# Leaky-ReLU handling of the score banks on ScalarE, VectorE and TensorE, and the starting values of several semaphores

A Trainium2 kernel in raw Bass, reviewed for correctness before it was run.

## The reference

~~~python
import numpy as np
import jax
import jax.numpy as jnp
def _softmax(x, axis=-1):
    return jax.nn.softmax(x, axis=axis)
def _gelu(x):
    return jax.nn.gelu(x, approximate=True)
def _silu(x):
    return jax.nn.silu(x)
def _sigmoid(x):
    return jax.nn.sigmoid(x)
def _layernorm(x, axis=-1, eps=1e-05):
    m = jnp.mean(x, axis=axis, keepdims=True)
    v = jnp.var(x, axis=axis, keepdims=True)
    return (x - m) / jnp.sqrt(v + eps)
def _scatter_add(tgt, idx, src, axis=0):
    return tgt.at[idx].add(src)
def _segment_sum(src, seg, n):
    return jax.ops.segment_sum(src, seg, n)
kernel_name = 'mk_adj_resnorm_d1_adj_r2_1f7e69'
def setup_inputs(seed: int=0):
    np.random.seed(seed)
    _w = jnp.asarray
    def _rec_inputs():
        import jax
        import jax.numpy as jnp
        _gk = jax.random.key(seed)
        x = -0.0001071 + 1.001 * jax.random.normal(jax.random.fold_in(_gk, 1), (8, 1500, 64), jnp.float32)
        _w = (1.0 + jnp.arange(1500, dtype=jnp.float32)) ** (-0.5)
        _w = _w / _w.mean()
        _pij = jnp.clip(0.0106667 * _w[:, None] * _w[None, :], 0.0, 1.0)
        _a = jax.random.uniform(jax.random.fold_in(_gk, 2), (8, 1500, 1500)) < _pij
        _af = _a.astype(jnp.float32)
        adj = _af
        return (x, adj)
    x, adj = _rec_inputs()
    def _L0_gnn_setup():
        import jax, jax.numpy as jnp
        import numpy as np
        B, N, F = (2, 1500, 64)
        H, OUT, ATT = (4, 16, 16)
        DENSITY = 0.01
        key = jax.random.key(seed)
        ks = jax.random.split(key, 6)
        h = jax.random.normal(ks[0], (B, N, F), dtype=jnp.float32)
        a = (jax.random.uniform(ks[1], (B, N, N)) < DENSITY).astype(jnp.float32)
        glorot = lambda k, shape: jax.random.uniform(k, shape, jnp.float32, -1.0, 1.0) * jnp.sqrt(6.0 / (shape[-2] + shape[-1]))
        kernel = glorot(ks[2], (H, F, OUT))
        attention_kernel = glorot(ks[3], (H, F, ATT))
        attention_kernel_2 = glorot(ks[4], (H, F, ATT))
        bias = jax.random.normal(ks[5], (1, 1, H, OUT), dtype=jnp.float32) * 0.01
        return {'h': h, 'a': a, 'kernel': kernel, 'attention_kernel': attention_kernel, 'attention_kernel_2': attention_kernel_2, 'bias': bias}
    _L0_gnn_all = _L0_gnn_setup()
    _L0_gnn_in = {k: v for k, v in _L0_gnn_all.items() if k in ('kernel', 'attention_kernel', 'attention_kernel_2', 'bias')}
    del _L0_gnn_all
    return {'x': x, 'adj': adj, 'L0_gnn_kernel': _L0_gnn_in['kernel'], 'L0_gnn_attention_kernel': _L0_gnn_in['attention_kernel'], 'L0_gnn_attention_kernel_2': _L0_gnn_in['attention_kernel_2'], 'L0_gnn_bias': _L0_gnn_in['bias']}
def reference(x, adj, L0_gnn_kernel, L0_gnn_attention_kernel, L0_gnn_attention_kernel_2, L0_gnn_bias):
    import jax
    import jax.numpy as jnp
    def _L0_gnn_ref(h, a, kernel, attention_kernel, attention_kernel_2, bias):
        import jax, jax.numpy as jnp
        import numpy as np
        B, N, F = (2, 1500, 64)
        H, OUT, ATT = (4, 16, 16)
        DENSITY = 0.01
        feats = jnp.einsum('bnf,hfo->bhno', h, kernel)
        f_self = jnp.einsum('bnf,hfd->hbnd', h, attention_kernel)
        f_other = jnp.einsum('bnf,hfd->hbdn', h, attention_kernel_2)
        a_h = a[None]
        scores = jnp.einsum('hbnd,hbdm->hbnm', f_self, f_other)
        masked = a_h * scores
        masked = jnp.where(masked >= 0, masked, 0.2 * masked)
        masked = masked / jnp.sqrt(jnp.float32(ATT))
        masked = masked + jnp.where(a_h == 0, jnp.float32(-1000000000.0), jnp.float32(0.0))
        attn = jax.nn.softmax(masked, axis=-1)
        attn = attn * jnp.where(a_h == 0, jnp.float32(0.0), jnp.float32(1.0))
        attn = jnp.transpose(attn, (1, 0, 2, 3))
        node_features = jnp.einsum('bhnm,bhmo->bhno', attn, feats)
        node_features = node_features + jnp.transpose(bias, (0, 2, 1, 3))
        node_features = jax.nn.relu(node_features)
        node_features = jnp.transpose(node_features, (0, 2, 1, 3))
        return node_features.reshape(-1, N, H * OUT)
    x = _layernorm(x + _L0_gnn_ref(x, adj, L0_gnn_kernel, L0_gnn_attention_kernel, L0_gnn_attention_kernel_2, L0_gnn_bias), axis=-1)
    return x
_drawn_inputs = setup_inputs
def setup_inputs(seed=0):
    import zlib
    import numpy as np
    out = dict(_drawn_inputs(seed))
    spreads = {}
    factors = {'L0_gnn_bias': 7.56}
    for name, (base, spread) in spreads.items():
        noise = np.random.default_rng([zlib.crc32(name.encode()), seed]).standard_normal(out[name].shape)
        drawn = base * np.exp(spread * noise) if base else spread * noise
        out[name] = jnp.asarray(drawn.astype(out[name].dtype))
    for name, factor in factors.items():
        out[name] = (out[name] * factor).astype(out[name].dtype)
    return out
~~~

## The kernel before

This version passed the check below.

~~~python
from contextlib import ExitStack
import concourse.bass as bass
from concourse import mybir
F32 = mybir.dt.float32
BF16 = mybir.dt.bfloat16
I32 = mybir.dt.int32
ALU = mybir.AluOpType
ACT = mybir.ActivationFunctionType
AX_X = mybir.AxisListType.X
P = 128
B, N, F, H, D = 8, 1500, 64, 4, 16
T = 125
NT = N // T
SJ = 4
W = SJ * T
NS = NT // SJ
NPAD = 1536
PAIRS = 2 * NT
QB = NS * PAIRS
HF = H * D
OW = 32
BIG = 2.0 ** 100
GAIN = 4.0
SCALE = 0.05
EPS = 1e-5
SELF_PART = (0, 0, 1, 1, 0, 2)
OTHER_PART = (0, 1, 0, 1, 2, 0)
KR = D * len(SELF_PART)
SAFE = 60.0
ROOT_STEPS = 3
NEWTON = NS + 2 + 3 * ROOT_STEPS
CONSTS = 12
STACK_DMAS = 2 * H * len(SELF_PART)
PREP_ROUNDS = 8
PREP_AT = range(4, 4 + 2 * PREP_ROUNDS, 2)
OUT_AT = [PAIRS * (s + 1) + 4 for s in range(NS - 1)]
FINISH_AFTER = (2, 6, 7, 8, 9, 10, 11, 12, 18)
ROUNDS = PREP_ROUNDS + NS
def gat_layer(nc, x, adj, w_feat, w_self, w_other, bias, out):
    with ExitStack() as ctx:
        def sb(name, shape, dt):
            return ctx.enter_context(nc.sbuf_tensor(name, shape, dt))
        def sem(name):
            return ctx.enter_context(nc.semaphore(name))
        w_proj = sb("w_proj", [F, 2 * HF], F32)
        w_val = sb("w_val", [F, HF], F32)
        bias_rep = sb("bias_rep", [P, HF], F32)
        ident = sb("ident", [P, P], F32)
        head_sum = sb("head_sum", [P, 2 * H], F32)
        x_sb = [sb(f"x_sb{p}", [P, NT, F], F32) for p in range(2)]
        xT = sb("xT", [F, N], F32)
        proj = sb("proj", [P, N], F32)
        rest = sb("rest", [P, N], F32)
        parts = [sb(f"part{k}", [P, N], BF16) for k in range(3)]
        self_st = [sb(f"self_st{p}", [KR, H, N], BF16) for p in range(2)]
        other_st = [sb(f"other_st{p}", [KR, H, NPAD], BF16) for p in range(2)]
        vals = [sb(f"vals{p}", [P, NT, H, OW], F32) for p in range(2)]
        stage = sb("stage", [P, SJ, N], F32)
        am1 = [sb(f"am1_{k}", [P, SJ, NPAD], BF16) for k in range(2)]
        shift = sb("shift", [P, H, NT, T], BF16)
        probs = sb("probs", [P, 3, H, W], F32)
        relu_dve = sb("relu_dve", [P, 2, W], F32)
        relu_act = sb("relu_act", [P, 2, W], F32)
        o_sb = sb("o_sb", [P, W], F32)
        den = sb("den", [P, SJ * H], F32)
        rden = sb("rden", [P, SJ * H], F32)
        ob = sb("ob", [P, SJ, HF], F32)
        yb = sb("yb", [P, SJ, HF], F32)
        sq = sb("sq", [P, SJ, HF], F32)
        mean = sb("mean", [P, SJ], F32)
        cent = [sb(f"cent{p}", [P, NT, HF], F32) for p in range(2)]
        var = sb("var", [P, NT], F32)
        rstd = sb("rstd", [P, NT], F32)
        nwt = sb("nwt", [P, NT], F32)
        z = ctx.enter_context(nc.psum_tensor("z", [P, 6, 512], F32))
        numer = ctx.enter_context(nc.psum_tensor("numer", [P, 512], F32))
        misc = ctx.enter_context(nc.psum_tensor("misc", [P, 512], F32))
        weights_in = sem("weights_in")
        x_in = sem("x_in")
        stage_in = [sem(f"stage_in{j}") for j in range(SJ)]
        stage_free = sem("stage_free")
        consts = sem("consts")
        misc_full = sem("misc_full")
        misc_free = sem("misc_free")
        splits = sem("splits")
        stacks_in = sem("stacks_in")
        scored = sem("scored")
        half = sem("half")
        added = sem("added")
        leaky_act = sem("leaky_act")
        leaky_dve = sem("leaky_dve")
        masked = sem("masked")
        expd = sem("expd")
        pv_done = sem("pv_done")
        numer_free = sem("numer_free")
        resid = sem("resid")
        squared = sem("squared")
        epi = sem("epi")
        mean_ready = sem("mean_ready")
        centered = sem("centered")
        newton = sem("newton")
        rstd_ready = sem("rstd_ready")
        normed = sem("normed")
        shift_ready = sem("shift_ready")
        am1_init = sem("am1_init")
        gate_pe = sem("gate_pe")
        gate_pool = sem("gate_pool")
        stored = [sem(f"stored{p}") for p in range(2)]
        block = ctx.enter_context(nc.Block())
        def at(i, par, per, n):
            return i * (2 * per) + (par * per + n)
        NEXT = lambda i, par: 2 * i + 1 if par == 0 else (2 * i + 2) % B
        @block.sync
        def _(sp):
            def load_x(b, buf):
                sp.dma_start(x_sb[buf][0:T, :, :],
                             x[b, :, :].rearrange("(j p) f -> p j f", p=T)).then_inc(x_in, 16)
            def load_adj(b, tile, j):
                sp.dma_start(stage[0:T, j, :], adj[b, tile * T:(tile + 1) * T, :]).then_inc(stage_in[j], 16)
            def stack(buf):
                for g in range(len(SELF_PART)):
                    for h in range(H):
                        rows = slice(g * D, (g + 1) * D)
                        sp.dma_start(self_st[buf][rows, h, :],
                                     parts[SELF_PART[g]][h * D:(h + 1) * D, :]).then_inc(stacks_in, 16)
                        sp.dma_start(other_st[buf][rows, h, 0:N],
                                     parts[OTHER_PART[g]][HF + h * D:HF + (h + 1) * D, :]).then_inc(stacks_in, 16)
            load_x(0, 0)
            sp.dma_start(w_proj[:, 0:HF].rearrange("f (h d) -> f h d", h=H),
                         w_self.rearrange("h f d -> f h d")).then_inc(weights_in, 16)
            sp.dma_start(w_proj[:, HF:2 * HF].rearrange("f (h d) -> f h d", h=H),
                         w_other.rearrange("h f d -> f h d")).then_inc(weights_in, 16)
            sp.dma_start(w_val[:, :].rearrange("f (h d) -> f h d", h=H),
                         w_feat.rearrange("h f d -> f h d")).then_inc(weights_in, 16)
            sp.dma_start(bias_rep[:, :],
                         bias.rearrange("a b h d -> (a b) (h d)").broadcast_to([P, HF])).then_inc(weights_in, 16)
            for j in range(SJ):
                load_adj(0, j, j)
            sp.wait_ge(splits, 5)
            sp.wait_ge(consts, CONSTS)
            stack(0)
            with sp.Fori(0, B // 2) as i:
                for par in range(2):
                    sp.wait_ge(resid, at(i, par, NS, 0))
                    load_x(NEXT(i, par), 1 - par)
                    for st in range(NS):
                        last = st == NS - 1
                        for j in range(SJ):
                            sp.wait_ge(stage_free, at(i, par, NT, st * SJ + j + SJ + 1))
                            load_adj(NEXT(i, par) if last else 2 * i + par, j if last else (st + 1) * SJ + j, j)
                        if st == 1:
                            sp.wait_ge(splits, at(i, par, 5, 10))
                            stack(1 - par)
                    sp.wait_ge(normed, at(i, par, 1, 1))
                    sp.dma_start(out[2 * i + par, :, :].rearrange("(j p) f -> p j f", p=T),
                                 cent[par][0:T, :, :]).then_inc(stored[par], 16)
            for p in range(2):
                sp.wait_ge(stored[p], 16 * (B // 2))
            sp.wait_ge(stacks_in, 16 * STACK_DMAS * (B + 1))
        @block.gpsimd
        def _(pool):
            pool.sem_inc(stage_free, SJ)
            pool.memset(ident[:, :], 0.0).then_inc(consts, 1)
            pool.memset(head_sum[:, :], 1.0).then_inc(consts, 1)
            pool.memset(shift[:, :, :, :], 0.0).then_inc(consts, 1)
            for p in range(2):
                pool.memset(vals[p][:, :, :, :], 0.0).then_inc(consts, 1)
                pool.memset(other_st[p][:, :, N:NPAD], 0.0).then_inc(consts, 1)
            pool.wait_ge(consts, 7)
            pool.affine_select(out=ident[:, :], in_=ident[:, :], compare_op=ALU.not_equal, fill=1.0, base=0,
                               pattern=[[-1, P]], channel_multiplier=1).then_inc(consts, 1)
            pool.affine_select(out=head_sum[:, :], in_=head_sum[:, :], compare_op=ALU.is_ge, fill=0.0, base=0,
                               pattern=[[-D, 2 * H]], channel_multiplier=1).then_inc(consts, 1)
            for p in range(2):
                pool.memset(vals[p][:, :, :, D:D + 1], 1.0).then_inc(consts, 1)
            pool.wait_ge(consts, 11)
            pool.affine_select(out=head_sum[:, :], in_=head_sum[:, :], compare_op=ALU.is_ge, fill=0.0, base=D - 1,
                               pattern=[[D, 2 * H]], channel_multiplier=-1).then_inc(consts, 1)
            pool.affine_select(out=shift[:, :, :, :].rearrange("p h j n -> p (h j) n"),
                               in_=shift[:, :, :, :].rearrange("p h j n -> p (h j) n"),
                               compare_op=ALU.not_equal, fill=BIG, base=0, pattern=[[0, H * NT], [-1, T]],
                               channel_multiplier=1).then_inc(shift_ready, 1)
            pool.memset(am1[0][:, :, :], 1.0).then_inc(am1_init, 1)
            pool.memset(am1[1][:, :, :], 1.0).then_inc(am1_init, 1)
            pool.wait_ge(am1_init, 2)
            def convert(buf, j):
                pool.sem_inc(gate_pool, 1)
                pool.tensor_scalar(am1[buf][0:T, j, 0:N], stage[0:T, j, :], -1.0, 1.0,
                                   ALU.add, ALU.mult).then_inc(stage_free, 1)
            def split(done):
                pool.sem_inc(gate_pool, 1)
                pool.tensor_scalar(parts[0][:, :], proj[:, :], 1.0, 0.0, ALU.mult, ALU.add).then_inc(splits, 1)
                pool.wait_ge(splits, done + 1)
                pool.tensor_tensor(rest[:, :], proj[:, :], parts[0][:, :], ALU.subtract).then_inc(splits, 1)
                pool.wait_ge(splits, done + 2)
                pool.sem_inc(gate_pool, 1)
                pool.tensor_scalar(parts[1][:, :], rest[:, :], 1.0, 0.0, ALU.mult, ALU.add).then_inc(splits, 1)
                pool.wait_ge(splits, done + 3)
                pool.tensor_tensor(rest[:, :], rest[:, :], parts[1][:, :], ALU.subtract).then_inc(splits, 1)
                pool.wait_ge(splits, done + 4)
                pool.sem_inc(gate_pool, 1)
                pool.tensor_scalar(parts[2][:, :], rest[:, :], 1.0, 0.0, ALU.mult, ALU.add).then_inc(splits, 1)
            def center(i, par, st):
                rows = cent[par][0:T, st * SJ:(st + 1) * SJ, :]
                pool.wait_ge(mean_ready, at(i, par, NS, st + 1))
                if st == 0:
                    pool.wait_ge(stored[par], 16 * i)
                pool.tensor_tensor(rows, yb[0:T, :, :],
                                   mean[0:T, :].unsqueeze(2).broadcast_to([T, SJ, HF]),
                                   ALU.subtract).then_inc(centered, 1)
                pool.wait_ge(centered, at(i, par, NS, st + 1))
                pool.tensor_tensor(sq[0:T, :, :], rows, rows, ALU.mult).then_inc(squared, 1)
            pool.wait_ge(misc_free, 1 + 6)
            split(0)
            for j in range(SJ):
                pool.wait_ge(stage_in[j], 16)
                convert(0, j)
            with pool.Fori(0, B // 2) as i:
                for par in range(2):
                    for st in range(NS):
                        pool.wait_ge(masked, at(i, par, QB, st * PAIRS))
                        for j in range(SJ):
                            pool.wait_ge(stage_in[j], at(i, par, 16 * NS, 16 * (st + 2)))
                            convert((par * NS + st + 1) % 2, j)
                        if st == 0:
                            pool.wait_ge(misc_free, at(i, par, ROUNDS, PREP_ROUNDS + 1 + 6))
                            pool.wait_ge(stacks_in, at(i, par, 16 * STACK_DMAS, 16 * STACK_DMAS))
                            split(at(i, par, 5, 5))
                        else:
                            center(i, par, st - 1)
                    center(i, par, NS - 1)
                    pool.wait_ge(rstd_ready, at(i, par, 1, 1))
                    pool.tensor_tensor(cent[par][0:T, :, :], cent[par][0:T, :, :],
                                       rstd[0:T, :].unsqueeze(2).broadcast_to([T, NT, HF]),
                                       ALU.mult).then_inc(normed, 1)
        @block.tensor
        def _(pe):
            pe.wait_ge(consts, CONSTS)
            pe.wait_ge(weights_in, 64)
            def xT_round(buf, r, n):
                pe.wait_ge(misc_free, n)
                pe.sem_inc(gate_pe, 1)
                for k in range(SJ):
                    m = nc.tensor.transpose(misc[0:F, k * T:(k + 1) * T], x_sb[buf][0:T, r * SJ + k, :],
                                            ident[0:T, 0:T])
                m.then_inc(misc_full, 1)
            def proj_round(r, n):
                pe.wait_ge(misc_free, n)
                nc.tensor.matmul(misc[:, 0:W], w_proj[:, :], xT[:, r * W:(r + 1) * W],
                                 start=True, stop=True).then_inc(misc_full, 1)
            def vals_round(r, n):
                pe.wait_ge(misc_free, n)
                for c in range(8 * r, min(8 * r + 8, NT)):
                    m = nc.tensor.matmul(misc[0:T, (c - 8 * r) * HF:(c - 8 * r + 1) * HF], xT[:, c * T:(c + 1) * T],
                                         w_val[:, :], start=True, stop=True)
                m.then_inc(misc_full, 1)
            def prep_round(buf, r, n):
                if r < 3:
                    xT_round(buf, r, n)
                elif r < 6:
                    proj_round(r - 3, n)
                else:
                    vals_round(r - 6, n)
            def out_round(n):
                pe.wait_ge(misc_free, n)
                for j in range(SJ):
                    m = nc.tensor.transpose(misc[0:T, j * P:(j + 1) * P], o_sb[:, j * T:(j + 1) * T], ident[:, :])
                m.then_inc(misc_full, 1)
            pe.wait_ge(x_in, 16)
            for r in range(PREP_ROUNDS):
                prep_round(0, r, r + 1)
            def scores(q, par):
                st, c, g = q // PAIRS, (q // 2) % NT, q % 2
                for k in range(2):
                    h = 2 * g + k
                    m = nc.tensor.matmul(z[:, 2 * (q % 3) + k, 0:W], other_st[par][0:KR, h, c * T:c * T + P],
                                         self_st[par][0:KR, h, st * W:(st + 1) * W], start=True, stop=False,
                                         skip_group_check=True)
                m.then_inc(scored, 1)
            def masks(q, par):
                st, c, g = q // PAIRS, (q // 2) % NT, q % 2
                if g == 0:
                    nc.tensor.matmul(z[:, 2 * (q % 3), 0:W], other_st[par][0:KR, 0, c * T:c * T + P],
                                     self_st[par][0:KR, 0, st * W:(st + 1) * W], start=False, stop=True,
                                     skip_group_check=True)
                for k in range(2):
                    for j in range(SJ):
                        m = nc.tensor.matmul(z[:, 2 * (q % 3) + k, j * T:(j + 1) * T],
                                             am1[(par * NS + st) % 2][:, j, c * T:c * T + P],
                                             shift[:, 2 * g + k, st * SJ + j, :], start=False, stop=True,
                                             skip_group_check=True)
                m.then_inc(masked, 1)
            def values(c, par, slot):
                for h in range(H):
                    m = nc.tensor.matmul(numer[h * OW:(h + 1) * OW, 0:W], vals[par][0:T, c, h, :],
                                         probs[0:T, slot, h, :], start=c == 0, stop=c == NT - 1,
                                         skip_group_check=True)
                m.then_inc(pv_done, 1)
            pe.wait_ge(shift_ready, 1)
            with pe.Fori(0, B // 2) as i:
                for par in range(2):
                    pe.wait_ge(stacks_in, at(i, par, 16 * STACK_DMAS, 16 * STACK_DMAS))
                    prep, epilogues = 0, 0
                    for q in range(2):
                        pe.wait_ge(expd, at(i, par, QB, q + 1))
                        scores(q, par)
                    for q in range(QB):
                        st, c, g = q // PAIRS, (q // 2) % NT, q % 2
                        if q % PAIRS == 0:
                            pe.wait_ge(stage_free, at(i, par, NT, SJ + SJ * (st + 1)))
                        pe.wait_ge(leaky_act, at(i, par, QB, q + 1))
                        pe.wait_ge(leaky_dve, at(i, par, QB, q + 1))
                        if g:
                            pe.wait_ge(added, at(i, par, NS * NT, q // 2 + 1))
                        masks(q, par)
                        if q + 2 < QB:
                            pe.wait_ge(expd, at(i, par, QB, q + 3))
                            scores(q + 2, par)
                        if g == 1 and q > 1:
                            t = q // 2 - 1
                            pe.wait_ge(expd, at(i, par, QB, q + 2))
                            if t % NT == 0:
                                pe.wait_ge(numer_free, at(i, par, NS, t // NT + 1))
                            values(t % NT, par, t % 3)
                        if q in PREP_AT:
                            if prep == 0:
                                pe.wait_ge(x_in, at(i, par, 16, 32))
                            prep_round(1 - par, prep, at(i, par, ROUNDS, PREP_ROUNDS + prep + epilogues + 1))
                            prep += 1
                        if q in OUT_AT:
                            pe.wait_ge(numer_free, at(i, par, NS, epilogues + 2))
                            out_round(at(i, par, ROUNDS, PREP_ROUNDS + prep + epilogues + 1))
                            epilogues += 1
                    pe.wait_ge(expd, at(i, par, QB, QB + 3))
                    values(NT - 1, par, (NS * NT - 1) % 3)
                    pe.wait_ge(numer_free, at(i, par, NS, NS + 1))
                    out_round(at(i, par, ROUNDS, PREP_ROUNDS + ROUNDS))
        @block.scalar
        def _(act):
            act.sem_inc(expd, 3)
            def leaky(q):
                bank = z[0:T, 2 * (q % 3), 0:W]
                nc.scalar.activation(relu_act[0:T, (q // 2) % 2, :] if q % 2 else bank, bank, ACT.Relu,
                                     scale=GAIN).then_inc(leaky_act, 1)
            with act.Fori(0, B // 2) as i:
                for par in range(2):
                    act.wait_ge(scored, at(i, par, QB, 1))
                    leaky(0)
                    for q in range(QB):
                        if q + 1 < QB:
                            act.wait_ge(scored, at(i, par, QB, q + 2))
                            leaky(q + 1)
                        act.wait_ge(masked, at(i, par, QB, q + 1))
                        if q % 2 == 0:
                            act.wait_ge(pv_done, at(i, par, NS * NT, q // 2 + 1))
                        nc.scalar.activation(probs[0:T, (q // 2) % 3, 2 * (q % 2):2 * (q % 2) + 2, :],
                                             z[0:T, 2 * (q % 3):2 * (q % 3) + 2, 0:W], ACT.Exp,
                                             scale=SCALE).then_inc(expd, 1)
        @block.vector
        def _(dve):
            dve.sem_inc(misc_free, 1)
            dve.sem_inc(numer_free, 1)
            dve.sem_inc(pv_done, 3)
            def take(buf, r, n):
                dve.wait_ge(misc_full, n)
                if r < 3:
                    nc.vector.tensor_copy(xT[:, r * W:(r + 1) * W], misc[0:F, 0:W]).then_inc(misc_free, 1)
                elif r < 6:
                    nc.vector.tensor_copy(proj[:, (r - 3) * W:(r - 2) * W], misc[:, 0:W]).then_inc(misc_free, 1)
                elif r < 8:
                    c0 = 8 * (r - 6)
                    c1 = min(c0 + 8, NT)
                    nc.vector.tensor_copy(vals[buf][0:T, c0:c1, :, 0:D],
                                          misc[0:T, 0:(c1 - c0) * HF].rearrange("p (c h d) -> p c h d", c=c1 - c0, h=H)
                                          ).then_inc(misc_free, 1)
            def leaky(q, i, par):
                first, second = 2 * (q % 3), 2 * (q % 3) + 1
                dve.wait_ge(scored, at(i, par, QB, q + 1))
                nc.vector.tensor_scalar(relu_dve[0:T, q % 2, :], z[0:T, second, 0:W], 0.0, GAIN,
                                        ALU.max, ALU.mult).then_inc(half, 1)
                if q % 2:
                    dve.wait_ge(leaky_act, at(i, par, QB, q + 1))
                    nc.vector.tensor_tensor(z[0:T, first, 0:W], z[0:T, first, 0:W], relu_act[0:T, (q // 2) % 2, :],
                                            ALU.add).then_inc(added, 1)
                dve.wait_ge(half, at(i, par, QB, q + 1))
                nc.vector.tensor_tensor(z[0:T, second, 0:W], z[0:T, second, 0:W], relu_dve[0:T, q % 2, :],
                                        ALU.add).then_inc(leaky_dve, 1)
            def finish(step, st, i, par, misc_n):
                summed = misc[0:T, 0:SJ * P].rearrange("p (j c) -> p j c", c=OW)
                if step == 0:
                    dve.wait_ge(pv_done, at(i, par, NS * NT, (st + 1) * NT + 3))
                    nc.vector.tensor_copy(o_sb[:, :], numer[:, 0:W]).then_inc(numer_free, 1)
                elif step == 1:
                    dve.wait_ge(misc_full, misc_n)
                    nc.vector.tensor_scalar(den[0:T, :], summed[:, :, D], 1e-30, None, ALU.max).then_inc(epi, 1)
                elif step == 2:
                    dve.wait_ge(epi, at(i, par, 4 * NS, 4 * st + 1))
                    nc.vector.reciprocal(rden[0:T, :], den[0:T, :]).then_inc(epi, 1)
                elif step == 3:
                    dve.wait_ge(epi, at(i, par, 4 * NS, 4 * st + 2))
                    nc.vector.tensor_tensor(ob[0:T, :, :].rearrange("p j (h d) -> p (j h) d", d=D),
                                            summed[:, :, 0:D],
                                            rden[0:T, :].unsqueeze(2).broadcast_to([T, SJ * H, D]),
                                            ALU.mult).then_inc(misc_free, 1)
                elif step == 4:
                    dve.wait_ge(misc_free, misc_n + 1)
                    nc.vector.tensor_tensor(ob[0:T, :, :], ob[0:T, :, :],
                                            bias_rep[0:T, :].unsqueeze(1).broadcast_to([T, SJ, HF]),
                                            ALU.add).then_inc(epi, 1)
                elif step == 5:
                    dve.wait_ge(epi, at(i, par, 4 * NS, 4 * st + 3))
                    nc.vector.scalar_tensor_tensor(yb[0:T, :, :], ob[0:T, :, :], 0.0,
                                                   x_sb[par][0:T, st * SJ:(st + 1) * SJ, :], ALU.max,
                                                   ALU.add).then_inc(resid, 1)
                elif step == 6:
                    dve.wait_ge(resid, at(i, par, NS, st + 1))
                    nc.vector.reduce_sum(mean[0:T, :], yb[0:T, :, :], axis=AX_X).then_inc(epi, 1)
                elif step == 7:
                    dve.wait_ge(epi, at(i, par, 4 * NS, 4 * st + 4))
                    nc.vector.tensor_scalar(mean[0:T, :], mean[0:T, :], 1.0 / HF, None,
                                            ALU.mult).then_inc(mean_ready, 1)
                elif step == 8:
                    dve.wait_ge(squared, at(i, par, NS, st + 1))
                    nc.vector.reduce_sum(var[0:T, st * SJ:(st + 1) * SJ], sq[0:T, :, :],
                                         axis=AX_X).then_inc(newton, 1)
            def inverse_root(i, par):
                n = [NS]
                def before():
                    dve.wait_ge(newton, at(i, par, NEWTON, n[0]))
                    n[0] += 1
                v, y, t = var[0:T, :], rstd[0:T, :], nwt[0:T, :]
                before()
                nc.vector.tensor_scalar(v, v, 1.0 / HF, EPS, ALU.mult, ALU.add).then_inc(newton, 1)
                before()
                dve.wait_ge(normed, at(i, par, 1, 0))
                nc.vector.tensor_scalar(t.bitcast(I32), v.bitcast(I32), 1, None,
                                        ALU.logical_shift_right).then_inc(newton, 1)
                before()
                nc.vector.tensor_scalar(y.bitcast(I32), t.bitcast(I32), -1.0, float(0x5F3759DF),
                                        ALU.mult, ALU.add).then_inc(newton, 1)
                for step in range(ROOT_STEPS):
                    before()
                    nc.vector.tensor_tensor(t, y, y, ALU.mult).then_inc(newton, 1)
                    before()
                    nc.vector.scalar_tensor_tensor(t, t, -0.5, v, ALU.mult, ALU.mult).then_inc(newton, 1)
                    before()
                    nc.vector.scalar_tensor_tensor(y, t, 1.5, y, ALU.add, ALU.mult
                                                   ).then_inc(*((rstd_ready, 1) if step == ROOT_STEPS - 1
                                                                else (newton, 1)))
                assert n[0] == NEWTON + 1
            dve.wait_ge(consts, CONSTS)
            for r in range(PREP_ROUNDS):
                take(0, r, r + 1)
            with dve.Fori(0, B // 2) as i:
                for par in range(2):
                    prep, epilogues = 0, 0
                    for q in range(QB):
                        leaky(q, i, par)
                        if q - 1 in PREP_AT:
                            take(1 - par, prep, at(i, par, ROUNDS, PREP_ROUNDS + prep + epilogues + 1))
                            prep += 1
                        if q - 2 in OUT_AT:
                            epilogues += 1
                            late = prep + epilogues
                        for step, dq in enumerate(FINISH_AFTER):
                            st = (q - dq) // PAIRS - 1
                            if q >= PAIRS + 1 and (q - dq) % PAIRS == 0 and 0 <= st < NS - 1:
                                finish(step, st, i, par,
                                       at(i, par, ROUNDS, PREP_ROUNDS + late) if step else None)
                    for step in range(9):
                        finish(step, NS - 1, i, par, at(i, par, ROUNDS, PREP_ROUNDS + ROUNDS))
                    inverse_root(i, par)
_INS = ["x", "adj", "L0_gnn_kernel", "L0_gnn_attention_kernel", "L0_gnn_attention_kernel_2", "L0_gnn_bias"]
def kernel(**inputs):
    import numpy as _np
    import concourse.bacc as _bacc
    from concourse import mybir as _mybir
    from concourse.bass_utils import run_bass_kernel_spmd as _run
    nc = _bacc.Bacc("TRN2", target_bir_lowering=False, num_devices=1)
    arrays, args = {}, []
    for name in _INS:
        a = _np.ascontiguousarray(inputs[name])
        arrays[f"in_{name}"] = a
        args.append(nc.dram_tensor(f"in_{name}", a.shape, _mybir.dt.from_np(a.dtype), kind="ExternalInput").ap())
    out = nc.dram_tensor("out", (B, N, F), F32, kind="ExternalOutput").ap()
    gat_layer(nc, *args, out)
    r = _run(nc, [arrays], core_ids=[0])
    return r.results[0]["out"]
~~~

## The change

The leaky slope is built as z + 4·relu(z). ScalarE now writes 4·relu(z) in place for the first bank of both head pairs, and TensorE adds the scores back with a second accumulating matmul. This removes the `relu_act` buffer, the `added` semaphore and one VectorE add per odd step. The semaphores `stored`, `resid`, `normed` and `masked` start with a credit, and their waits move up by the same amount, so that no first-trip wait is for zero.

~~~diff
--- before.py
+++ after.py
@@ -59,9 +59,8 @@
         am1 = [sb(f"am1_{k}", [P, SJ, NPAD], BF16) for k in range(2)]
         shift = sb("shift", [P, H, NT, T], BF16)
         probs = sb("probs", [P, 3, H, W], F32)
         relu_dve = sb("relu_dve", [P, 2, W], F32)
-        relu_act = sb("relu_act", [P, 2, W], F32)
         o_sb = sb("o_sb", [P, W], F32)
         den = sb("den", [P, SJ * H], F32)
         rden = sb("rden", [P, SJ * H], F32)
         ob = sb("ob", [P, SJ, HF], F32)
@@ -85,9 +84,8 @@
         splits = sem("splits")
         stacks_in = sem("stacks_in")
         scored = sem("scored")
         half = sem("half")
-        added = sem("added")
         leaky_act = sem("leaky_act")
         leaky_dve = sem("leaky_dve")
         masked = sem("masked")
         expd = sem("expd")
@@ -124,8 +122,10 @@
                         sp.dma_start(self_st[buf][rows, h, :],
                                      parts[SELF_PART[g]][h * D:(h + 1) * D, :]).then_inc(stacks_in, 16)
                         sp.dma_start(other_st[buf][rows, h, 0:N],
                                      parts[OTHER_PART[g]][HF + h * D:HF + (h + 1) * D, :]).then_inc(stacks_in, 16)
+            sp.sem_inc(stored[0], 16)
+            sp.sem_inc(stored[1], 16)
             load_x(0, 0)
             sp.dma_start(w_proj[:, 0:HF].rearrange("f (h d) -> f h d", h=H),
                          w_self.rearrange("h f d -> f h d")).then_inc(weights_in, 16)
             sp.dma_start(w_proj[:, HF:2 * HF].rearrange("f (h d) -> f h d", h=H),
@@ -140,9 +140,9 @@
             sp.wait_ge(consts, CONSTS)
             stack(0)
             with sp.Fori(0, B // 2) as i:
                 for par in range(2):
-                    sp.wait_ge(resid, at(i, par, NS, 0))
+                    sp.wait_ge(resid, at(i, par, NS, 1))
                     load_x(NEXT(i, par), 1 - par)
                     for st in range(NS):
                         last = st == NS - 1
                         for j in range(SJ):
@@ -150,17 +150,18 @@
                             load_adj(NEXT(i, par) if last else 2 * i + par, j if last else (st + 1) * SJ + j, j)
                         if st == 1:
                             sp.wait_ge(splits, at(i, par, 5, 10))
                             stack(1 - par)
-                    sp.wait_ge(normed, at(i, par, 1, 1))
+                    sp.wait_ge(normed, at(i, par, 1, 2))
                     sp.dma_start(out[2 * i + par, :, :].rearrange("(j p) f -> p j f", p=T),
                                  cent[par][0:T, :, :]).then_inc(stored[par], 16)
             for p in range(2):
-                sp.wait_ge(stored[p], 16 * (B // 2))
+                sp.wait_ge(stored[p], 16 * (B // 2) + 16)
             sp.wait_ge(stacks_in, 16 * STACK_DMAS * (B + 1))
         @block.gpsimd
         def _(pool):
             pool.sem_inc(stage_free, SJ)
+            pool.sem_inc(normed, 1)
             pool.memset(ident[:, :], 0.0).then_inc(consts, 1)
             pool.memset(head_sum[:, :], 1.0).then_inc(consts, 1)
             pool.memset(shift[:, :, :, :], 0.0).then_inc(consts, 1)
             for p in range(2):
@@ -203,9 +204,9 @@
             def center(i, par, st):
                 rows = cent[par][0:T, st * SJ:(st + 1) * SJ, :]
                 pool.wait_ge(mean_ready, at(i, par, NS, st + 1))
                 if st == 0:
-                    pool.wait_ge(stored[par], 16 * i)
+                    pool.wait_ge(stored[par], 16 * i + 16)
                 pool.tensor_tensor(rows, yb[0:T, :, :],
                                    mean[0:T, :].unsqueeze(2).broadcast_to([T, SJ, HF]),
                                    ALU.subtract).then_inc(centered, 1)
                 pool.wait_ge(centered, at(i, par, NS, st + 1))
@@ -217,9 +218,9 @@
                 convert(0, j)
             with pool.Fori(0, B // 2) as i:
                 for par in range(2):
                     for st in range(NS):
-                        pool.wait_ge(masked, at(i, par, QB, st * PAIRS))
+                        pool.wait_ge(masked, at(i, par, QB, st * PAIRS + 1))
                         for j in range(SJ):
                             pool.wait_ge(stage_in[j], at(i, par, 16 * NS, 16 * (st + 2)))
                             convert((par * NS + st + 1) % 2, j)
                         if st == 0:
@@ -234,8 +235,9 @@
                                        rstd[0:T, :].unsqueeze(2).broadcast_to([T, NT, HF]),
                                        ALU.mult).then_inc(normed, 1)
         @block.tensor
         def _(pe):
+            pe.sem_inc(masked, 1)
             pe.wait_ge(consts, CONSTS)
             pe.wait_ge(weights_in, 64)
             def xT_round(buf, r, n):
                 pe.wait_ge(misc_free, n)
@@ -278,12 +280,11 @@
                                          skip_group_check=True)
                 m.then_inc(scored, 1)
             def masks(q, par):
                 st, c, g = q // PAIRS, (q // 2) % NT, q % 2
-                if g == 0:
-                    nc.tensor.matmul(z[:, 2 * (q % 3), 0:W], other_st[par][0:KR, 0, c * T:c * T + P],
-                                     self_st[par][0:KR, 0, st * W:(st + 1) * W], start=False, stop=True,
-                                     skip_group_check=True)
+                nc.tensor.matmul(z[:, 2 * (q % 3), 0:W], other_st[par][0:KR, 2 * g, c * T:c * T + P],
+                                 self_st[par][0:KR, 2 * g, st * W:(st + 1) * W], start=False, stop=True,
+                                 skip_group_check=True)
                 for k in range(2):
                     for j in range(SJ):
                         m = nc.tensor.matmul(z[:, 2 * (q % 3) + k, j * T:(j + 1) * T],
                                              am1[(par * NS + st) % 2][:, j, c * T:c * T + P],
@@ -309,10 +310,8 @@
                         if q % PAIRS == 0:
                             pe.wait_ge(stage_free, at(i, par, NT, SJ + SJ * (st + 1)))
                         pe.wait_ge(leaky_act, at(i, par, QB, q + 1))
                         pe.wait_ge(leaky_dve, at(i, par, QB, q + 1))
-                        if g:
-                            pe.wait_ge(added, at(i, par, NS * NT, q // 2 + 1))
                         masks(q, par)
                         if q + 2 < QB:
                             pe.wait_ge(expd, at(i, par, QB, q + 3))
                             scores(q + 2, par)
@@ -339,26 +338,26 @@
         def _(act):
             act.sem_inc(expd, 3)
             def leaky(q):
                 bank = z[0:T, 2 * (q % 3), 0:W]
-                nc.scalar.activation(relu_act[0:T, (q // 2) % 2, :] if q % 2 else bank, bank, ACT.Relu,
-                                     scale=GAIN).then_inc(leaky_act, 1)
+                nc.scalar.activation(bank, bank, ACT.Relu, scale=GAIN).then_inc(leaky_act, 1)
             with act.Fori(0, B // 2) as i:
                 for par in range(2):
                     act.wait_ge(scored, at(i, par, QB, 1))
                     leaky(0)
                     for q in range(QB):
                         if q + 1 < QB:
                             act.wait_ge(scored, at(i, par, QB, q + 2))
                             leaky(q + 1)
-                        act.wait_ge(masked, at(i, par, QB, q + 1))
+                        act.wait_ge(masked, at(i, par, QB, q + 2))
                         if q % 2 == 0:
                             act.wait_ge(pv_done, at(i, par, NS * NT, q // 2 + 1))
                         nc.scalar.activation(probs[0:T, (q // 2) % 3, 2 * (q % 2):2 * (q % 2) + 2, :],
                                              z[0:T, 2 * (q % 3):2 * (q % 3) + 2, 0:W], ACT.Exp,
                                              scale=SCALE).then_inc(expd, 1)
         @block.vector
         def _(dve):
+            dve.sem_inc(resid, 1)
             dve.sem_inc(misc_free, 1)
             dve.sem_inc(numer_free, 1)
             dve.sem_inc(pv_done, 3)
             def take(buf, r, n):
@@ -373,18 +372,14 @@
                     nc.vector.tensor_copy(vals[buf][0:T, c0:c1, :, 0:D],
                                           misc[0:T, 0:(c1 - c0) * HF].rearrange("p (c h d) -> p c h d", c=c1 - c0, h=H)
                                           ).then_inc(misc_free, 1)
             def leaky(q, i, par):
-                first, second = 2 * (q % 3), 2 * (q % 3) + 1
+                bank = z[0:T, 2 * (q % 3) + 1, 0:W]
                 dve.wait_ge(scored, at(i, par, QB, q + 1))
-                nc.vector.tensor_scalar(relu_dve[0:T, q % 2, :], z[0:T, second, 0:W], 0.0, GAIN,
+                nc.vector.tensor_scalar(relu_dve[0:T, q % 2, :], bank, 0.0, GAIN,
                                         ALU.max, ALU.mult).then_inc(half, 1)
-                if q % 2:
-                    dve.wait_ge(leaky_act, at(i, par, QB, q + 1))
-                    nc.vector.tensor_tensor(z[0:T, first, 0:W], z[0:T, first, 0:W], relu_act[0:T, (q // 2) % 2, :],
-                                            ALU.add).then_inc(added, 1)
                 dve.wait_ge(half, at(i, par, QB, q + 1))
-                nc.vector.tensor_tensor(z[0:T, second, 0:W], z[0:T, second, 0:W], relu_dve[0:T, q % 2, :],
+                nc.vector.tensor_tensor(bank, bank, relu_dve[0:T, q % 2, :],
                                         ALU.add).then_inc(leaky_dve, 1)
             def finish(step, st, i, par, misc_n):
                 summed = misc[0:T, 0:SJ * P].rearrange("p (j c) -> p j c", c=OW)
                 if step == 0:
@@ -412,9 +407,9 @@
                     nc.vector.scalar_tensor_tensor(yb[0:T, :, :], ob[0:T, :, :], 0.0,
                                                    x_sb[par][0:T, st * SJ:(st + 1) * SJ, :], ALU.max,
                                                    ALU.add).then_inc(resid, 1)
                 elif step == 6:
-                    dve.wait_ge(resid, at(i, par, NS, st + 1))
+                    dve.wait_ge(resid, at(i, par, NS, st + 2))
                     nc.vector.reduce_sum(mean[0:T, :], yb[0:T, :, :], axis=AX_X).then_inc(epi, 1)
                 elif step == 7:
                     dve.wait_ge(epi, at(i, par, 4 * NS, 4 * st + 4))
                     nc.vector.tensor_scalar(mean[0:T, :], mean[0:T, :], 1.0 / HF, None,
@@ -431,9 +426,9 @@
                 v, y, t = var[0:T, :], rstd[0:T, :], nwt[0:T, :]
                 before()
                 nc.vector.tensor_scalar(v, v, 1.0 / HF, EPS, ALU.mult, ALU.add).then_inc(newton, 1)
                 before()
-                dve.wait_ge(normed, at(i, par, 1, 0))
+                dve.wait_ge(normed, at(i, par, 1, 1))
                 nc.vector.tensor_scalar(t.bitcast(I32), v.bitcast(I32), 1, None,
                                         ALU.logical_shift_right).then_inc(newton, 1)
                 before()
                 nc.vector.tensor_scalar(y.bitcast(I32), t.bitcast(I32), -1.0, float(0x5F3759DF),
~~~

## The check

The check is the build for the chip, then a run in the instruction-level simulator with its race detector on. The run must end, and the outputs must be finite and agree with the reference within bounds. The ways it can end:

A. it passes
B. a data race: two accesses to the same memory (SBUF, PSUM or DRAM) that nothing orders, a PSUM bank conflict among them
C. a semaphore race: a wait that different increments can meet, or an increment or clear that is not ordered with a wait and can change what the wait sees
D. deadlock or hang: instructions wait on each other for ever, whether the build finds the cycle, the simulator stops, or the run times out
E. NaN or inf turns up in an output or on the way
F. wrong values: finite, but they differ from the reference by more than the check allows
G. a read of memory that was never written or still holds another tile's data, or an access out of bounds
H. the build refuses the kernel: no space, an operand or instruction that the hardware rules do not allow, or a check of the builder such as low-precision accumulation
I. the chip stops the program with an error

## The review, before the run

Constants: NS = 3, NT = 12, PAIRS = 24, QB = 72, B // 2 = 4 trips with two parities each.

**First score bank (highest risk).**
- `scores(q)` writes bank `2*(q%3)` with `start=True`. ScalarE then overwrites rows 0:T in place after `scored` reaches q+1.
- TensorE adds the scores again with `start=False`, after `pe.wait_ge(leaky_act, at(i, par, QB, q + 1))`.
- The Trainium skill's PSUM page says ScalarE writes leave the written-bits alone and that a later matmul without the first flag accumulates where they are set. The `start=True` matmul set them on columns 0:W, so the result is 4·relu(z) + z.
- The head index is right. `scores` puts h = 2g+k in bank k, so bank 0 holds head 2g, and the new operands use `2 * g`.
- The old kernel already did exactly this for g = 0.
- Rows 125..127 hold doubled scores, but only 0:T is read.

**Dropped `added` and DVE wait on `leaky_act`.**
- VectorE no longer touches the first bank, so nothing there needs `added`.
- The second bank is ordered by `scored` before and `leaky_dve` after. Its earlier reader, exp(q-3), is covered because scores(q) waits for `expd` at q+1 with a credit of 3.
- `relu_dve[q%2]` is rewritten at q+2 only after scores(q+2). That follows masks(q), which waited for `leaky_dve` of q.
- ScalarE uses even banks while VectorE uses odd ones, so there is no bank conflict. Exp reads both only after `masked`.

**New late read of the stacks.**
- masks(71) now reads `self_st[par]` and `other_st[par]`; before, the last such read was in masks(70).
- The next parity refills that buffer in `stack(1 - par)`, after the `splits` wait. GpSimd issues that split only after `masked` at st = 0.
- That wait is 72k+1 with a credit of 1, so all 72 masks of the previous batch have finished, and `masked` rides on the last matmul of each group. The order holds.

**Credits against waits.**
- `masked`: +1 from PE. GpSimd waits for `st * PAIRS + 1` and ScalarE for `q + 2`. These are its only two waiters, and both moved.
- `resid`: +1 from DVE. SP waits for 3k+1 and step 6 for st+2. Both moved.
- `normed`: +1 from GpSimd. SP waits for k+2 and VectorE for k+1. Both moved.
- `stored[p]`: +16 from SP. GpSimd waits for 16i+16, the credit plus i stores. The final wait is 80 = 16 + 4·16.
- The credits on `masked`, `resid` and `normed` come from the engine that makes the later increments, like the existing `expd` and `misc_free`.

**`stored` (least trusted).**
- It mixes a sequencer increment with DMA completions, and no semaphore did that before. The skill's DMA page advises a dedicated semaphore that is 0 at first DMA use.
- By causality it is sound. SP executes the credit before any store, and a batch's store follows `normed`, which follows that batch's wait in `center`.
- Two stores on one parity cannot be in flight together, since the next waits through GpSimd for the first. The count stays a multiple of 16. What remains is a possible tool check on mixed use.

**Deadlock.**
- ScalarE runs leaky(q+1) before exp(q), and scores(q+1) is always issued before masks(q). scores(q+2) needs only exp(q-1).
- The first-trip waits for 1 and 16 are met by increments placed at the start of each engine's block, before that engine's first wait.

**Other checks.**
- The extra matmul carries no increment, so counts are unchanged.
- Shapes: K = 96, columns up to 1503 of 1536 with the padding zeroed, output 500 fp32 in one bank.
- No removed name is still used: `added`, `relu_act` and `first` are gone everywhere.
- VectorE's add still has one PSUM input.
- Numerics: head 2 gets the same six-term bf16 product and fp32 accumulation as head 0 had. Masked entries still get −2^100 and exp gives 0.

Chances: A 0.90, B 0.025, C 0.025, D 0.015, E 0.003, F 0.01, G 0.004, H 0.015, I 0.003.

Forecast: A

## The result

The version passed the check.

## Which parts matter

Each of these was run through the same check:

- the change without its part at lines 144 to 158 (from `sp.wait_ge(resid, at(i, par, NS, 0))`) of the kernel before: failed with a data race ("RaceCondition: Single-core race (core 0) / READ(cent0) without proper synchronization with prior op WRITE(cent0) which is Pool instruction #43, but this READ is only synchronized with Pool instructions through #42. The current op is SDMA packets on HWDGE queue of SP (qSPDynamicHW) engines 0,1,2,3,4 (#118 on engine 0). / Prior Instruction I-591 :  PL TensorTensor wait:S[stored0]>=R[Pool_tmp_588] out=[dt.float32@cent0_set:[[768, 125], [1, 256]]] in=[dt.float32@yb_set:[[256, 125], [1, 256]], dt.float32@mean_set:[[4, 125], [1, 4], [0, 64]]] op=AluOpType.subt")

## Why

The passing run covers the whole change, and the run with one part left out shows that at least one shifted wait carries weight. The remaining points rest on reading the code.

**`normed` and the store of `cent`.** GpSimd now starts `normed` at 1, and each batch's multiply by `rstd` adds 1. For batch k, counted from 0, the finished multiply brings it to k+2. SP waits with `sp.wait_ge(normed, at(i, par, 1, 2))`, which is k+2, so the store follows this batch's multiply.

With the SP part put back to its old text, that wait is k+1, which the credit and the earlier batches alone can meet. The store is then held only by SP's earlier waits. The last of these on the first trip is `stage_free` at 8+3+4+1 = 16: 4 credits, 4 converts before the loop, and 8 for `st` 0 and 1.

The next Pool data operation in code order is the subtract of `center(i, par, 0)`. The tool's report agrees. It names a subtract into `cent0` that waits on `stored0` as Pool #43, and says the DMA read is synchronized only through #42. The absolute number is not counted out here, only the order.

**`masked`.** PE adds the credit. ScalarE's wait moved to `q + 2`. Left at `q + 1`, exp(q) could read `z` after masks(q-1) only, and race with masks(q) (not run). GpSimd's wait moved to `st * PAIRS + 1`. Left alone, at `st` 1 or 2 `convert` could overwrite an `am1` buffer while the last masks of the previous strip still read it (not run).

**`stored`.** Both credits of 16 come first in SP's block. `center` waits for `16 * i + 16`, which means all i earlier stores of that parity have landed. Left at `16 * i`, the credit could stand in for the store of the previous trip in that count (not run).

**The first score bank.** ScalarE writes 4·relu(z) in place. PE then adds z after `pe.wait_ge(leaky_act, at(i, par, QB, q + 1))`, with `start=False`. The head index is `2 * g`, which matches `h = 2 * g + k` at k = 0. Had it stayed 0, the odd steps would add head 0's scores to head 2 and give wrong values (not run). `start=True` would have discarded the ScalarE result (not run).

**The stacks.** The extra matmul lets masks(71) read `self_st[par]` and `other_st[par]`. The refill waits for `splits`, and GpSimd issues that split only after its `masked` wait at `st == 0` of the next batch. That wait counts every mask of the earlier batches plus the credit, so the old stacks are finished with. It is not the only guard: GpSimd has by then waited for `rstd_ready` of the previous batch, which follows that batch's last `values`, and PE issues those after masks(71).

**What the evidence does not settle.** The left-out part holds three shifted waits: `resid`, `normed` and the final `stored`. The report names `cent0`, which belongs to `normed`, and does not test the other two. By the code, the `resid` shift on SP looks redundant: the previous batch's `normed` wait already follows all of that batch's `resid` increments (not run). No run shown isolates the new matmul, the removal of `added`, or any credit alone. Nor does any run show a need for the credits, since the earlier kernel passed with its waits for zero.

## On a chip

The skill's DMA page says a DMA semaphore must be 0 at first DMA use, and `sp.sem_inc(stored[0], 16)` leaves `stored` at 16 before its first store. The simulator accepted this, but nothing shown says how a chip treats it.

## The review in hindsight

The forecast of A was right. The deciding step was listing, for each credited semaphore, every waiter with its new threshold. For `normed` it was "SP waits for k+2 and VectorE for k+1. Both moved." The left-out run confirms that this arithmetic matters: the same credit with SP's old threshold becomes a race on `cent0`.

Following the extra matmul to its new late read of the stacks in masks(71) was also needed. The change lengthens that buffer's life, so the order that protects it had to be checked again.

The review gave its least trust to `stored` and treated `normed` in one line, which was right but did not say what an unmoved wait would let through. Counting SP's last `stage_free` wait shows that, with the old threshold, the store could overtake the first subtract of `center`. The review also did not notice that the `resid` wait on SP is already implied by the previous batch's `normed` wait.

## What to carry to other kernels

When a semaphore gains a starting credit, list every wait on it in every engine and raise each by the same amount. In the run shown, leaving the waits of one engine at their old values left an output DMA's read of a buffer unordered with its producer's write. To see what such an early wait really allows, take the waiter's other earlier waits and count the furthest producer instruction that any of them reaches.
